# A change to a kernel

A Trainium2 kernel in raw Bass. Each change is traced through the code before it is run; then its result is given, and at the end why.

## The inputs

From the reference program:

~~~python
kernel_name = 'mk_xattn_ffn_d1_seqx_r8_15c625'
~~~

The reference program's inputs, by name, type and shape:

~~~text
x: float32 [64, 128, 128]
ctx_1024: float32 [64, 120, 128]
mask_BxS2_bf0: bool [64, 120]
L0_xattn_wq: float32 [128, 128]
L0_xattn_bq: float32 [128]
L0_xattn_wk: float32 [128, 128]
L0_xattn_bk: float32 [128]
L0_xattn_wv: float32 [128, 128]
L0_xattn_bv: float32 [128]
L0_xattn_wo: float32 [128, 128]
L0_xattn_bo: float32 [128]
L0_ffn_gate_w: float32 [128, 8]
L0_ffn_bias: float32 [8]
L0_ffn_up_w: float32 [8, 128, 512]
L0_ffn_up_b: float32 [8, 512]
L0_ffn_down_w: float32 [8, 512, 128]
L0_ffn_down_b: float32 [8, 128]
L0_ffn_sw_up: float32 [128, 512]
L0_ffn_sb_up: float32 [512]
L0_ffn_sw_down: float32 [512, 128]
L0_ffn_sb_down: float32 [128]
~~~

## The kernel

This version passes the check below. Parts that the changes do not touch are left out, as marked.

~~~python
from contextlib import ExitStack
import numpy as np
import concourse.bass as bass
from concourse import mybir
F32 = mybir.dt.float32
F32R = mybir.dt.float32r
BF16 = mybir.dt.bfloat16
U8 = mybir.dt.uint8
I32 = mybir.dt.int32
ALU = mybir.AluOpType
ACT = mybir.ActivationFunctionType
AX = mybir.AxisListType
NB, LQ, LK, D = 64, 128, 120, 128
NE, FF = 8, 512
GB = 4
NG = NB // GB
T = GB * LQ
TK = GB * LK
BIG = float(2.0 ** 100)
EPS = 1e-5
SCALE = float(1.0 / np.sqrt(8.0))
TOK = NB * LQ
NFULL = 2 * TOK // T
NHALF = NE - 1
NT = NFULL + NHALF
ROOMS = [q for h in range(NE) for q in [(h * NFULL // NE + j, False) for j in range(NFULL // NE)] + ([(h, True)] if h < NHALF else [])]
REGION = TOK + T
XROWS = NE * REGION + (NE - 1) * T
RW = 140
R_W, R_F, R_ID, R_PAD = 128, 136, 137, 138
WW = 2064
W_UPL, W_DNH, W_DNL, W_UPB, W_DNB, W_F, W_OH = 512, 1024, 1536, 2048, 2052, 2053, 2056
LATE_BATCH = {
# ... lines 34 to 41 left out
LATE_GROUP = {
# ... lines 43 to 46 left out
LATE_PORTION = {
# ... lines 48 to 52 left out
TILE_FROM = (14.7, 40.06, 45.42, 68.76, 94.58, 231.86, 246.49, 347.29, 351.04, 363.66, 377.84)
PORTIONS = ((0, 2), (2, 4), (4, 6), (6, 8), (8, 10), (10, 12), (12, 14), (14, 15), (15, 16))
NPOR = len(PORTIONS)
PORTION_OF = [p for p, (a, z) in enumerate(PORTIONS) for _ in range(a, z)]
PB = 4 * max(z - a for a, z in PORTIONS)
NRB = 4
EARLY = len(TILE_FROM) - 1
TILES = ([("shared", n) for n in range(EARLY)] + [("routed", r) for r in range(NT)]
# ... lines 61 to 63 left out
PARTS = [GB // 2 if kind == "routed" and ROOMS[r][1] else GB for kind, r in TILES]
RPARTS = PARTS[R0:R0 + NT]
FINS = [ti for ti, (kind, _) in enumerate(TILES) if kind == "shared"]
FIN_FROM, FIN_STEP, FIN_STEP_LAST = 20.0, 3.6, 2.6
NX, NP, RG, NWT, NXT, NWS, NYO, NF, NFX = 5, 8, 5, 4, 3, 7, 3, 10, 15
NFS = 5
C_ID, C_TRIL, C_PRIO, C_MJ, C_SEL, C_EPS = 0, 128, 256, 264, 268, 272
NV = 2 * NE + 1
C_BASE, C_TAU, C_TAV, C_SUB, C_EO, C_REG, C_TOK, C_PAD, C_N = 274, 282, 322, 362, 402, 420, 438, 502, 506
KB = LK // 4
HW = 9
HEAD_AT = (0, 23, 46, 96)
RANK, SCAN = 18, 5
def constants():
# ... lines 78 to 89 left out
    c[:, C_EO:C_EO + NV] = 128 * np.append(np.tile(np.arange(NE), 2), NE - 1)
    c[:, C_REG:C_REG + NV] = REGION * np.append(np.tile(np.arange(NE), 2), NE)
# ... lines 92 to 94 left out
def mask_constants():
    c = np.zeros((4, 32, 4, 128), np.float32)
    key = KB * np.arange(4)[None, :, None] + np.arange(KB)[:, None, None]
    c[:, 0:KB] = np.where(key > np.arange(128), -BIG, 0.0)
    c[:, KB] = 1.0
    one = np.zeros((4, 32, 32), np.float32)
    one[:, 0:KB, 0:KB] = np.eye(KB)
    return c.reshape(128, 512), one.reshape(128, 32)
def stage_order():
    plan = []
    end = 448.0
    def us(time, stage, n, i=0):
        plan.append((time, len(plan), stage, n, i))
    def at(slot, stage, n, i=0):
        us(7.0 * slot, stage, n, i)
    for slot, stage in ((-9, "km"), (-7.1, "zeros"), (-6.4, "masks"), (-6.3, "ids"), (-3.15, "zeros2"), (-3.1, "vis"), (-3.0, "bo")):
# ... lines 111 to 181 left out
        for (stage, i), time in zip((("er", 0), ("route", 0), ("route", 1), ("rank", 0), ("place", 0), ("route", 2)), times):
# ... lines 183 to 187 left out
    def quarter(x):
        if x < 4 * EARLY:
            ti = max(int(x // 4), 0)
            return end + TILE_FROM[ti] + (x / 4 - ti) * (TILE_FROM[ti + 1] - TILE_FROM[ti])
        ti = min(int(x // 4), len(TILES))
        rows = sum(PARTS[EARLY:ti]) + (x / 4 - ti) * (PARTS[ti] if ti < len(TILES) else GB)
        return end + TILE_FROM[EARLY] + 1.6 * rows
    for ti, (kind, n) in enumerate(TILES):
        def on(k, stage, i=0, ti=ti):
            us(quarter(4 * ti + k), stage, ti, i)
# ... lines 198 to 215 left out
    for f, ti in enumerate(FINS):
        time = done[-1] + (FIN_STEP if done[-1] < last else FIN_STEP_LAST) if f else quarter(4 * LATE0) + FIN_FROM
        time = max(time, quarter(4 * ti + 9.0))
        done.append(time)
        load = done[f - NF] + .2 if f >= NF else quarter(4 * LATE0 + 9) + .01 * f
        plan.append((done[f - NFX] + .55 if f >= NFX else quarter(4 * LATE0) - 90 + 7 * f, len(plan), "f_x", f, 0))
        plan.append((load, len(plan), "f_load", f, 0))
        plan.append((time - 2.2, len(plan), "fsum", f, 0))
        plan.append((time - .4, len(plan), "sum", f, 0))
        plan.append((time, len(plan), "fin", f, 0))
        plan.append((time + .5, len(plan), "out", f, 0))
    return [(s, n, i) for _, _, s, n, i in sorted(plan)]
EMPTIES = {"xT": ("xTs", 1), "k": ("k", 1), "q": ("q", 1), "V": ("V", 1), "A": ("max", 4), "nmT": ("nmTs", 1),
           "B": ("exp", 4), "PV": ("us", 1), "tz": ("norm", 1), "tO": ("oTs", 1), "wo": ("x1", 1), "x2T": ("x2Ts", 1), "router": ("router", 1),
           "rank": ("place", 1), "up": ("gelu", 1), "down": ("ye", 1), "t_xT": ("t_xs", 1), "yT": ("yo", 1), "sum": ("fin", 1), "bo": ("bo", 1), "vis": ("vis", 1)}
def bank_table(order):
    scores, others, table = [(i, None) for i in range(5)], [(i, None) for i in range(5, 8)], {}
    freed_by = {v: k for k, (v, _) in EMPTIES.items()}
    tiles = False
    def pool(stage):
        return scores if tiles or stage in ("A", "B") else others
    for stage, n, i in order:
# ... lines 238 to 240 left out
        if stage in EMPTIES and not (stage == "down" and i):
            table[stage, n, i] = [pool(stage).pop(0) for _ in range(EMPTIES[stage][1])]
        if stage in freed_by:
# ... lines 244 to 249 left out
def xattn_moe_kernel(nc, x, ctxT, mask, maskT, wqT, wkT, wvT, woT, bqT, bkT, bvT, bo, gate_w, gbias,
                     up_w, down_w, wtail, sw_up, sb_upT, sw_down, sb_downT, consts, causal, unit, out):
    m_dram = nc.dram_tensor("m_scratch", (NB, LK), BF16, kind="Internal").ap()
    x1_dram = nc.dram_tensor("x1_scratch", (TOK, D), F32, kind="Internal").ap()
    xs_dram = nc.dram_tensor("xs_scratch", (XROWS, RW), F32, kind="Internal").ap()
    y_dram = nc.dram_tensor("y_scratch", (2 * TOK + NT * T, D), F32, kind="Internal").ap()
    w_dram = nc.dram_tensor("w_scratch", (NE * 128, WW), F32, kind="Internal").ap()
    order = stage_order()
    bank_of = bank_table(order)
    def fin_group(f):
        return TILES[FINS[f]][1]
    with ExitStack() as ctx:
        def sb(name, shape, dt=F32):
            return ctx.enter_context(nc.sbuf_tensor(name, shape, dt))
        def sem(name):
            return ctx.enter_context(nc.semaphore(name))
        def f(ap):
            return ap.bitcast(F32)
        banks = [ctx.enter_context(nc.psum_tensor(f"bank{i}", [128, 512], F32)) for i in range(8)]
# ... lines 269 to 348 left out
        shb = sb("shb", [128, 8])
        stg_ = [x2t[:, 12, :], x2t[:, 13, :]]
        wrow = x2t[:, 8:12, :].rearrange("p a b -> p (a b)")
        wtmp = sb("wtmp", [128, 4, NE])
        ws_ = [sb(f"ws{i}", [128, 4]) for i in range(NWS)]
        ti_ = [sb(f"ti{i}", [128, 4], I32) for i in range(NWS)]
        second = sb("second", [128, 4])
        place = sb("place", [128, 4])
        am = sb("am", [128, 4])
        ar = sb("ar", [128, 4])
        gf_ = [sb(f"gf{i}", [128, T]) for i in range(2)]
        ye_ = [sb(f"ye{i}", [128, T]) for i in range(2)]
        xh_ = [sb(f"xh{i}", [128, T], F32R) for i in range(2)]
        xl_ = [sb(f"xl{i}", [128, T], F32R) for i in range(2)]
        gh_ = [sb(f"gh{i}", [128, T], F32R) for i in range(RG)]
        gl_ = [sb(f"gl{i}", [128, T], F32R) for i in range(3)]
        with ExitStack() as attention:
            def asb(name, shape, dt=F32):
                return attention.enter_context(nc.sbuf_tensor(name, shape, dt))
# ... lines 368 to 373 left out
            kT_ = [asb(f"kT{i}", [128, TK]) for i in range(3)]
        def room(name, floats, used):
            if floats > used:
                sb(name, [128, floats - used])
        ge = kblk_[0][0:1, :, :, :].rearrange("p b j k -> p (b j k)")[:, 0:NT * (NV + 1)].rearrange("p (t e) -> p t e", t=NT)
        ohe = kblk_[1][0:1, :, :, :].rearrange("p b j k -> p (b j k)")[:, 0:NT * NV].rearrange("p (t e) -> p t e", t=NT)
        pre = qblk_[0][0:1, :, :, :].rearrange("p b j k -> p (b j k)")[:, 0:NT * NV].rearrange("p (t e) -> p t e", t=NT)
        xt_ = [sb(f"xt{i}", [128, 4, RW]) for i in range(NXT)]
        wt_ = [sb("wt0", [128, WW], F32R)]
        fx_ = [sb(f"fx{i}", [128, GB, 128]) for i in range(NFX - 7)]
        room("room_k", 2 * 16 * (LK + LQ), NXT * 4 * RW + WW + (NFX - 7) * T)
        yo_ = [sb(f"yo{i}", [128, 4, 128]) for i in range(NYO)]
        fa_ = [sb(f"fa{i}", [128, GB, 128]) for i in range(NF - 8)]
        fb_ = [sb(f"fb{i}", [128, GB, 128]) for i in range(NF - 8)]
        room("room_v", 2 * 16 * 128, (NYO + 2 * NF - 16) * T)
        fx_ += [sb(f"fx{i}", [128, GB, 128]) for i in range(NFX - 7, NFX - 4)]
        fs_ = [sb(f"fs{i}", [128, GB, 128]) for i in range(NFS)]
        room("room_p", NP * 512, (NFS + 3) * T)
        wt_ += [sb(f"wt{1 + i}", [128, WW], F32R) for i in range(2)]
        room("room_r", NRB * PB * RW, 2 * WW)
        wt_.append(sb("wt3", [128, WW], F32R))
        room("room_x", NX * T, WW)
        fa_ = [f(wt_[i // 2][:, 1024 * (i % 2):1024 * (i % 2) + T]).rearrange("p (b h) -> p b h", b=GB) for i in range(8)] + fa_
        fb_ = [f(wt_[i // 2][:, 1024 * (i % 2) + T:1024 * (i % 2) + 2 * T]).rearrange("p (b h) -> p b h", b=GB) for i in range(8)] + fb_
        fx_ += [qT_[i][:, :].rearrange("p (b h) -> p b h", b=GB) for i in range(2)]
        fx_ += [xT[:, :].rearrange("p (b h) -> p b h", b=GB), xhat]
        gl_ += [sb(f"gl{i}", [128, T], F32R) for i in range(3, RG)]
        d_con, d_cau, d_qk, d_small, d_vis, d_km8, d_km, d_sh, d_wtl, d_trash = map(
            sem, ("d_con", "d_cau", "d_qk", "d_small", "d_vis", "d_km8", "d_km", "d_sh", "d_wtl", "d_trash"))
        d_x = [sem(f"d_x{i}") for i in range(NX)]
        d_cx = [sem(f"d_cx{i}") for i in range(2)]
# ... lines 405 to 407 left out
        d_qb = [sem(f"d_qb{i}") for i in range(2)]
        d_stg, d_wst, d_pad = map(sem, ("d_stg", "d_wst", "d_pad"))
        d_y = [sem(f"d_y{i}") for i in range(NYO)]
        d_sc = [sem(f"d_sc{i}") for i in range(NRB)]
        d_t = [sem(f"d_t{i}") for i in range(NXT)]
        d_wt = [sem(f"d_wt{i}") for i in range(NWT)]
        d_f = [sem(f"d_f{i}") for i in range(NF)]
        d_fx, d_fx2 = sem("d_fx"), sem("d_fx2")
        d_out, d_out0 = sem("d_out"), sem("d_out0")
        p_set, p_vz, p_kb, p_qb, p_rs1, p_rs2, p_xb, p_cut, p_wl, p_fs = map(
            sem, ("p_set", "p_vz", "p_kb", "p_qb", "p_rs1", "p_rs2", "p_xb", "p_cut", "p_wl", "p_fs"))
        v_set, v_msk, v_id, v_bob, v_km, v_vis, v_poi = map(sem, ("v_set", "v_msk", "v_id", "v_bob", "v_km", "v_vis", "v_poi"))
        v_st1, v_ag1, v_ve1, v_nb1, v_st2, v_ag2, v_ve2, v_nb2 = map(
            sem, ("v_st1", "v_ag1", "v_ve1", "v_nb1", "v_st2", "v_ag2", "v_ve2", "v_nb2"))
        v_mx, v_nh, v_nm, v_nT, v_rc, v_on, v_x1, v_z = map(
            sem, ("v_mx", "v_nh", "v_nm", "v_nT", "v_rc", "v_on", "v_x1", "v_z"))
        v_top, v_pos, v_idx, v_pad, v_bar, v_tab = map(sem, ("v_top", "v_pos", "v_idx", "v_pad", "v_bar", "v_tab"))
        v_xl, v_id2, v_wm, v_ws, v_lo, v_ye, v_yo, v_fin = map(
            sem, ("v_xl", "v_id2", "v_wm", "v_ws", "v_lo", "v_ye", "v_yo", "v_fin"))
        a_id, a_xh1, a_xT, a_K, a_Q, a_V, a_ex, a_U, a_oc, a_oT, a_xh2, a_x2T, a_er, a_wh, a_xh, a_ge, a_hi = map(
            sem, ("a_id", "a_xh1", "a_xT", "a_K", "a_Q", "a_V", "a_ex", "a_U", "a_oc", "a_oT", "a_xh2", "a_x2T", "a_er", "a_wh", "a_xh", "a_ge", "a_hi"))
        m_vis, m_bo, m_xT, m_K, m_Q, m_V, m_A, m_nT, m_B, m_PV, m_tz, m_tO, m_wo, m_x2T, m_rt, m_rk = map(
            sem, ("m_vis", "m_bo", "m_xT", "m_K", "m_Q", "m_V", "m_A", "m_nT", "m_B", "m_PV", "m_tz", "m_tO", "m_wo", "m_x2T", "m_rt", "m_rk"))
        m_tx, m_up, m_dn, m_yT, m_fs = map(sem, ("m_tx", "m_up", "m_dn", "m_yT", "m_fs"))
        def scattered(p):
            return 16 * sum(2 * GB * (z - a) for q, (a, z) in enumerate(PORTIONS) if q < p and q % NRB == p % NRB)
        def sent(r):
            return 16 * sum(RPARTS[r % NYO:r + 1:NYO])
        block = ctx.enter_context(nc.Block())
        @block.sync
        def _(e):
            def load_x(n):
                e.dma_start(x_[n % NX][:, :, :], x[GB * n:GB * n + GB].rearrange("b q d -> q b d")).then_inc(d_x[n % NX], 16)
            def load_m(n):
                for g in range(4):
                    e.dma_start(mrow_[n % 2][32 * g + KB:32 * g + KB + 1, :, :, :],
                                m_dram[GB * n:GB * n + GB].rearrange("b (c k) -> b c k", c=4).unsqueeze(0)).then_inc(d_m[n % 2], 16)
            def load_ctx(n):
                e.dma_start(cx_[n % 2][:, :], ctxT[:, TK * n:TK * n + TK]).then_inc(d_cx[n % 2], 16)
# ... lines 447 to 465 left out
            def set_up():
                load_m(1)
                e.dma_start(shb[:, 0:4], sb_upT).then_inc(d_sh, 16)
                e.dma_start(shb[:, 4:5], sb_downT).then_inc(d_sh, 16)
                e.dma_start(w_dram[:, W_UPB:WW], wtail).then_inc(d_wtl, 16)
                e.wait_ge(v_set, 1)
                for r in range(NE - 1):
                    e.dma_start(xs_dram[NE * REGION + T * r:NE * REGION + T * r + T].rearrange("(p c) w -> p c w", c=4),
                                padc[:, :, :]).then_inc(d_trash, 16)
            for stage, n, i in order:
# ... lines 476 to 522 left out
                elif stage == "t_load":
# ... lines 524 to 535 left out
                    N = PARTS[n]
                    e.dma_start(xt_[r % NXT][:, 0:N, :],
                                xs_dram[bass.ds(row, LQ * N)].rearrange("(p c) w -> p c w", c=N)).then_inc(d_t[r % NXT], 16)
                elif stage == "t_loadw":
                    r = TILES[n][1]
                    if r == 0:
                        e.wait_ge(d_wst, 16 * NE)
                        e.wait_ge(d_wtl, 16)
                        e.wait_ge(a_xh2, GB * NG)
                        for q in range(NX):
                            e.wait_ge(d_x1[q], 16 * ((NG - 1 - q) // NX + 1))
                    if r >= NWT:
                        e.wait_ge(v_ye, n - NWT + 1)
                    row = e.value_load(tab[0:1, NT + r:NT + r + 1], min_val=0, max_val=128 * (NE - 1))
                    e.dma_start(f(wt_[r % NWT][:, :]), w_dram[bass.ds(row, 128)]).then_inc(d_wt[r % NWT], 16)
                elif stage == "f_x":
                    ff, g = n, fin_group(n)
                    if ff == 0:
# ... lines 554 to 556 left out
                        for r in range(NX):
                            e.wait_ge(d_x1[r], 16 * ((NG - 1 - r) // NX + 1))
                    rows = x1_dram[T * g:T * g + T].rearrange("(b q) d -> q b d", b=GB)
                    if ff < NFX:
                        e.dma_start(fx_[ff][:, :, :], rows).then_inc(d_fx, 16)
                    else:
                        e.wait_ge(d_out0, 16 * (NG - NFX))
                        e.dma_start(fx_[ff - NFX][:, :, :], rows).then_inc(d_fx2, 16)
                elif stage == "f_load":
                    ff, g = n, fin_group(n)
                    if ff == 0:
                        for q in range(NYO):
                            e.wait_ge(d_y[q], sent(NT - 1 - (NT - 1 - q) % NYO))
                    if ff == 0:
                        e.wait_ge(v_ye, R0 + NT)
                    if ff >= NF:
                        e.wait_ge(p_fs, ff - NF + 1)
                    for c, dst in enumerate((fa_, fb_)):
                        e.dma_start(dst[ff % NF][:, :, :], y_dram[TOK * c + T * g:TOK * c + T * g + T]
                                    .rearrange("(b q) d -> q b d", b=GB)).then_inc(d_f[ff % NF], 16)
                elif stage == "out":
                    ff, g = n, fin_group(n)
                    e.wait_ge(v_fin, 7 * (ff + 1))
                    e.dma_start(out[GB * g:GB * g + GB].rearrange("b q d -> q b d"), fx_[ff % NFX][:, :, :]).then_inc(d_out0 if ff < NG - NFX else d_out, 16)
            e.wait_ge(d_out0, 16 * (NG - NFX))
            e.wait_ge(d_out, 16 * NFX)
        @block.scalar
        def _(e):
            e.wait_ge(d_con, 16)
            e.activation(identb[:, :], ident, ACT.Copy).then_inc(a_id, 1)
            for stage, n, i in order:
                k = 4 * n + i
                if stage == "w_split":
# ... lines 590 to 592 left out
                    e.wait_ge(d_stg, 32 * (n + 1))
                    e.activation(hi[:, 0:FF], stg_[0], ACT.Copy).then_inc(a_wh, 1)
                    e.activation(hi[:, W_DNH:W_DNH + FF], stg_[1], ACT.Copy).then_inc(a_wh, 1)
                elif stage == "xhat":
                    e.wait_ge(v_nb1, n + 1)
                    e.wait_ge(m_xT, n)
                    for b in range(GB):
                        e.activation(xhat[:, b, :], x_[n % NX][:, b, :], ACT.Identity, scale=rstd_[n % 2][:, b:b + 1],
                                     bias=nb_[n % 2][:, b:b + 1]).then_inc(a_xh1, 1)
                elif stage == "xTs":
                    bk = banks[bank_of["xT", n, 0][0][0]]
                    e.wait_ge(m_xT, n + 1)
                    e.wait_ge(m_Q, n)
                    e.activation(xT[:, :], bk[:, :], ACT.Copy).then_inc(a_xT, 1)
                elif stage == "k":
                    bk = banks[bank_of["k", n, 0][0][0]]
                    if n == 0:
                        e.wait_ge(d_qk, 64)
                    e.wait_ge(m_K, n + 1)
                    e.wait_ge(m_B, 16 * max(n - 2, 0))
                    e.activation(kT_[n % 3][:, :], bk[:, 0:TK], ACT.Identity, bias=bqk[:, 1:2]).then_inc(a_K, 1)
                elif stage == "q":
                    bk = banks[bank_of["q", n, 0][0][0]]
                    e.wait_ge(m_Q, n + 1)
                    e.wait_ge(m_A, 16 * max(n - 1, 0))
                    if n > 1:
                        e.wait_ge(d_qb[n % 2], 64 * (n // 2))
                    e.activation(qT_[n % 2][:, :], bk[:, :], ACT.Identity, bias=bqk[:, 0:1]).then_inc(a_Q, 1)
                elif stage == "V":
                    bk = banks[bank_of["V", n, 0][0][0]]
                    e.wait_ge(m_V, n + 1)
                    e.wait_ge(p_vz, 4)
                    e.wait_ge(m_PV, 4 * max(n - 1, 0))
                    e.activation(vm_[n % 2][0:LK, :, :, :].rearrange("p b g (j s) -> p (b g j) s", s=32)[:, :, 0:8],
                                 bk[0:LK, :].rearrange("p (h d) -> p h d", d=8), ACT.Copy).then_inc(a_V, 1)
                elif stage == "us":
                    t = GB * n + i
# ... lines 630 to 642 left out
                elif stage == "exp":
                    t = GB * n + i // 2
                    for g in (2 * (i % 2), 2 * (i % 2) + 1):
# ... lines 646 to 652 left out
                        e.activation(prob[u % NP][0:LK, :], banks[bi][0:LK, :], ACT.Exp, scale=sc[0:LK, 0:1],
                                     bias=padb[0:LK, t:t + 1]).then_inc(a_ex, 1)
                elif stage == "xh2":
                    p = PORTION_OF[n]
# ... lines 657 to 660 left out
                    for b in range(GB):
                        e.activation(x2r_[p % NRB][:, a + b, 0:128], x_[n % NX][:, b, :], ACT.Identity, scale=rstd2_[n % 2][:, b:b + 1],
                                     bias=nb2_[n % 2][:, b:b + 1]).then_inc(a_xh2, 1)
                elif stage == "x2Ts":
                    bk = banks[bank_of["x2T", n, 0][0][0]]
                    e.wait_ge(m_x2T, n + 1)
                    if n == 8:
                        e.wait_ge(d_wst, 16 * NE)
                        e.wait_ge(p_wl, 2 * (NE + 1))
                    e.activation(x2t[:, n, :], bk[:, :], ACT.Copy).then_inc(a_x2T, 1)
                elif stage == "er":
                    a, z = GB * PORTIONS[n][0], GB * PORTIONS[n][1]
                    e.wait_ge(v_z, PORTIONS[n][1])
                    e.activation(er[:, a:z, :], er[:, a:z, :], ACT.Exp, scale=-1.0).then_inc(a_er, 1)
                elif stage == "t_xs":
                    if n > 1:
# ... lines 677 to 681 left out
                    else:
                        e.wait_ge(a_x2T, r + 1)
                        src = x2t[:, r, :]
                    e.activation(xh_[n % 2][:, 0:LQ * PARTS[n]], src, ACT.Copy).then_inc(a_xh, 1)
                elif stage == "gelu":
                    e.wait_ge(m_up, k + 1)
# ... lines 688 to 692 left out
                    bias = f(wt_[r % NWT][:, W_UPB + i:W_UPB + i + 1]) if kind == "routed" else shb[:, i:i + 1]
                    w = LQ * PARTS[n]
                    e.activation(gf_[k % 2][:, 0:w], banks[bank_of["up", n, i][0][0]][:, 0:w], ACT.Gelu, bias=bias).then_inc(a_ge, 1)
                elif stage == "hi":
                    e.wait_ge(a_ge, k + 1)
                    if k >= RG:
                        e.wait_ge(m_dn, k - RG + 1)
                    w = LQ * PARTS[n]
                    e.activation(gh_[k % RG][:, 0:w], gf_[k % 2][:, 0:w], ACT.Copy).then_inc(a_hi, 1)
        @block.vector
        def _(e):
            def layer_norm_stats(n, src, stats, agg, var, s_st, s_ag, s_ve, s_rs, s_nb):
                e.wait_ge(s_nb, n)
                for b in range(GB):
                    e.bn_stats(stats[:, b, :], src[:, b, :]).then_inc(s_st, 1)
                e.wait_ge(s_st, 4 * (n + 1))
                for b in range(GB):
                    e.bn_aggr(agg[:, b, :], stats[:, b, :]).then_inc(s_ag, 1)
                e.wait_ge(s_ag, 4 * (n + 1))
                e.wait_ge(s_rs, n)
                e.tensor_scalar(var[:, :], agg[:, :, 1], EPS, None, ALU.add).then_inc(s_ve, 1)
            for stage, n, i in order:
                t = GB * n + i
                k = 4 * n + i
                if stage == "max":
                    t = GB * n + i // 2
                    for g in (2 * (i % 2), 2 * (i % 2) + 1):
# ... lines 720 to 722 left out
                        e.tensor_reduce(nm[:, g, i // 2, :], bk[:, 0:480].rearrange("p (j k) -> p j k", j=4),
                                        AX.X, ALU.max, negate=True).then_inc(v_mx, 1)
                elif stage == "km":
                    e.wait_ge(d_km8, 16)
                    e.tensor_scalar(km[:, :], km8[:, :].bitcast(U8), -BIG, None, ALU.mult).then_inc(v_km, 1)
                elif stage == "masks":
                    e.wait_ge(d_cau, 32)
# ... lines 730 to 732 left out
                elif stage == "ids":
                    e.wait_ge(d_con, 16)
                    e.tensor_copy(trilb[:, :], con[:, C_TRIL:C_TRIL + 128]).then_inc(v_id, 1)
                    e.tensor_copy(selb[:, :, :], con[:, C_SEL:C_SEL + 4].unsqueeze(2).to_broadcast([128, GB, LK])).then_inc(v_id, 1)
                    e.wait_ge(p_set, 5)
                    e.tensor_copy(padc[:, :, R_ID], con[:, C_PAD:C_PAD + 4]).then_inc(v_set, 1)
                elif stage == "vis":
                    e.wait_ge(d_vis, 16)
                    e.tensor_scalar(vis[0:LK, :], visu[0:LK, :], -1.0, 1.0, ALU.mult, ALU.add).then_inc(v_vis, 1)
                    bk = banks[bank_of["vis", 0, 0][0][0]]
                    e.wait_ge(m_vis, 1)
                    e.tensor_reduce(pt_[:, 0:1], bk[:, 64:128], AX.X, ALU.add).then_inc(v_poi, 1)
                    e.tensor_scalar(pz[:, :], bk[:, 0:64], 0.0, 3e38, ALU.is_equal, ALU.mult).then_inc(v_poi, 1)
                    e.wait_ge(v_poi, 2)
                    e.tensor_scalar(pt_[:, 1:2], pt_[:, 0:1], 0.0, None, ALU.is_gt).then_inc(v_poi, 1)
                    e.wait_ge(v_poi, 3)
                    e.tensor_scalar(pt_[:, 0:1], pt_[:, 1:2], -1.0, 1.0, ALU.mult, ALU.add).then_inc(v_poi, 1)
                    e.tensor_scalar(sc[:, :], pt_[:, 1:2], SCALE, None, ALU.mult).then_inc(v_poi, 1)
                    e.tensor_scalar(poison, pz[:, :], pt_[:, 1:2], 10.0, ALU.mult, ALU.mult).then_inc(v_poi, 1)
# ... lines 752 to 810 left out
                elif stage == "route":
                    a, z = GB * PORTIONS[n][0], GB * PORTIONS[n][1]
                    N = z - a
                    r0 = RANK * n
                    def bc(v):
                        return v[:, 0:N].unsqueeze(2).to_broadcast([128, N, NE])
                    prio = con[:, C_PRIO:C_PRIO + 8].unsqueeze(1).to_broadcast([128, N, NE])
                    S1, S2, EQ, M = s1[:, 0:N, :], s2[:, 0:N, :], eq[:, 0:N, :], Mb[:, 0:N, :]
                    def first_of(at, src, m, pm, hot):
                        e.wait_ge(v_top, r0 + at)
                        e.tensor_reduce(m[:, 0:N], src, AX.X, ALU.max).then_inc(v_top, 1)
                        e.wait_ge(v_top, r0 + at + 1)
                        e.tensor_tensor(EQ, src, bc(m), ALU.is_equal).then_inc(v_top, 1)
                        e.wait_ge(v_top, r0 + at + 2)
                        e.tensor_tensor(EQ, EQ, prio, ALU.mult).then_inc(v_top, 1)
                        e.wait_ge(v_top, r0 + at + 3)
                        e.tensor_reduce(pm[:, 0:N], EQ, AX.X, ALU.max).then_inc(v_top, 1)
                        e.wait_ge(v_top, r0 + at + 4)
                        e.tensor_tensor(oh[:, hot, 0:N, :], EQ, bc(pm), ALU.is_equal).then_inc(v_top, 1)
# ... lines 830 to 860 left out
                elif stage == "place":
                    a, z = GB * PORTIONS[n][0], GB * PORTIONS[n][1]
                    N = z - a
# ... lines 864 to 939 left out
                elif stage == "t_w":
# ... lines 941 to 944 left out
                    N = PARTS[n]
                    rows = xt_[r % NXT][:, 0:N, :]
                    e.tensor_tensor(wtmp[:, 0:N, :], rows[:, :, R_W:R_W + 8],
                                    f(wt_[r % NWT][:, W_OH:W_OH + 8]).unsqueeze(1).to_broadcast([128, N, NE]), ALU.mult).then_inc(v_wm, 1)
                    e.tensor_scalar(second[:, 0:N], rows[:, :, R_F], f(wt_[r % NWT][:, W_F:W_F + 1]), float(TOK),
                                    ALU.not_equal, ALU.mult).then_inc(v_wm, 1)
                    e.scalar_tensor_tensor(out=place[:, 0:N], in0=rows[:, :, R_PAD], scalar=float(T * r), in1=rows[:, :, R_ID],
                                           op0=ALU.mult, op1=ALU.add).then_inc(v_wm, 1)
                    e.wait_ge(v_wm, 3 * (r + 1))
                    if r >= NWS:
                        e.wait_ge(v_yo, r - NWS + 1)
                        e.wait_ge(d_y[(r - NWS) % NYO], sent(r - NWS))
                    e.tensor_tensor(ti_[r % NWS][:, 0:N], place[:, 0:N], second[:, 0:N], ALU.add).then_inc(v_id2, 1)
                    e.tensor_reduce(ws_[r % NWS][:, 0:N], wtmp[:, 0:N, :], AX.X, ALU.add).then_inc(v_ws, 1)
                elif stage == "lo":
                    e.wait_ge(a_hi, k + 1)
                    if k == 3:
                        e.wait_ge(m_B, 4 * NB)
# ... lines 963 to 966 left out
                elif stage == "ye":
# ... lines 968 to 970 left out
                    if kind == "routed":
                        if r > 1:
                            e.wait_ge(m_yT, r - 1)
                        w = LQ * PARTS[n]
                        e.tensor_scalar(ye_[r % 2][:, 0:w], bk[:, 0:w], f(wt_[r % NWT][:, W_DNB:W_DNB + 1]), None, ALU.add).then_inc(v_ye, 1)
                    else:
                        e.tensor_scalar(x2t[:, r, :], bk[:, :], shb[:, 4:5], 0.1, ALU.add, ALU.mult).then_inc(v_ye, 1)
                elif stage == "yo":
                    r = TILES[n][1]
                    N = PARTS[n]
                    bk = banks[bank_of["yT", n, 0][0][0]][:, 0:128 * N].rearrange("p (c h) -> p c h", c=N)
                    e.wait_ge(m_yT, r + 1)
                    if r == 0:
                        e.wait_ge(m_PV, NB)
                    if r >= NYO:
                        e.wait_ge(d_y[r % NYO], sent(r - NYO))
                    e.wait_ge(v_ws, r + 1)
                    e.tensor_tensor(yo_[r % NYO][:, 0:N, :], bk, ws_[r % NWS][:, 0:N].unsqueeze(2).to_broadcast([128, N, 128]),
                                    ALU.mult).then_inc(v_yo, 1)
                elif stage == "fin":
                    ff = n
                    bk = banks[bank_of["sum", n, 0][0][0]][:, :].rearrange("p (b h) -> p b h", b=GB)
                    fx = fx_[ff % NFX]
                    e.wait_ge(m_fs, ff + 1)
                    if ff < NFX:
                        e.wait_ge(d_fx, 16 * NFX)
                    else:
                        e.wait_ge(d_fx2, 16 * (NG - NFX))
                    e.wait_ge(v_fin, 7 * ff)
                    e.tensor_reduce(am[:, :], bk, AX.X, ALU.max, apply_absolute_value=True).then_inc(v_fin, 1)
                    e.wait_ge(v_fin, 7 * ff + 1)
                    e.tensor_scalar(am[:, :], am[:, :], 1e-6, None, ALU.add).then_inc(v_fin, 1)
                    e.wait_ge(v_fin, 7 * ff + 2)
                    e.reciprocal(ar[:, :], am[:, :]).then_inc(v_fin, 1)
                    e.wait_ge(v_fin, 7 * ff + 3)
                    for b in range(GB):
                        e.scalar_tensor_tensor(out=fx[:, b, :], in0=bk[:, b, :], scalar=ar[:, b:b + 1], in1=fx[:, b, :],
                                               op0=ALU.mult, op1=ALU.add).then_inc(v_fin, 1)
        @block.gpsimd
        def _(e):
            e.memset(onesb[:, :], 1.0).then_inc(p_set, 1)
            e.memset(nhalf[:, :], -0.5).then_inc(p_set, 1)
            e.memset(padc[:, :, :], 0.0).then_inc(p_set, 1)
            e.wait_ge(p_set, 3)
            e.memset(padc[:, :, R_F:R_F + 1], -1.0).then_inc(p_set, 1)
            e.memset(padc[:, :, R_PAD:R_PAD + 1], 1.0).then_inc(p_set, 1)
            e.memset(cA[:, 0:NE], 0.0).then_inc(p_set, 1)
            e.memset(cB[:, 0:NE], 0.0).then_inc(p_set, 1)
            e.memset(cC[:, 0:NE], 0.0).then_inc(p_set, 1)
            e.memset(cum[:, 0:1], 0.0).then_inc(p_set, 1)
            e.memset(cum[:, NV:NV + 1], 1e6).then_inc(p_set, 1)
            e.memset(kblk_[0][:, :, :, :], 0.0).then_inc(p_kb, 1)
            for stage, n, i in order:
                t = GB * n + i
                k = 4 * n + i
                if stage == "w_split":
                    row = wsh if n == NE else wrow.bitcast(F32R)
                    e.wait_ge(a_wh, 2 * n + 1)
                    e.tensor_tensor(row[:, W_UPL:W_UPL + FF], stg_[0], f(row[:, 0:FF]), ALU.subtract).then_inc(p_wl, 1)
                    e.wait_ge(a_wh, 2 * n + 2)
                    e.tensor_tensor(row[:, W_DNL:W_DNL + FF], stg_[1], f(row[:, W_DNH:W_DNH + FF]), ALU.subtract).then_inc(p_wl, 1)
                elif stage in ("zeros", "zeros2"):
                    q = int(stage == "zeros2")
                    if q == 0:
                        e.wait_ge(v_msk, 3)
                        e.wait_ge(v_id, 2)
                    else:
                        e.memset(kblk_[1][:, :, :, :], 0.0).then_inc(p_kb, 1)
                    e.memset(qblk_[q][:, :, :, :], 0.0).then_inc(p_qb, 1)
                    e.memset(vm_[q][:, :, :, :], 0.0).then_inc(p_vz, 1)
                    e.wait_ge(p_vz, 2 * q + 1)
                    e.memset(vm_[q][:, :, :, :].rearrange("p b g (j s) -> p (b g j) s", s=32)[:, :, 8:9], 1.0).then_inc(p_vz, 1)
                    for q in range(NRB if q else 0):
                        e.memset(x2r_[q][:, :, R_W:RW], 0.0).then_inc(p_set, 1)
                elif stage == "rs1":
                    e.wait_ge(v_ve1, n + 1)
                    if n > 1:
                        e.wait_ge(a_xh1, 4 * (n - 1))
                    e.tensor_tensor(rstd_[n % 2][:, :], ve[:, :], nhalf[:, :], ALU.pow).then_inc(p_rs1, 1)
                elif stage == "xb":
                    e.wait_ge(a_xh1, 4 * (n + 1))
                    e.wait_ge(v_bob, 1)
                    e.tensor_tensor(x_[n % NX][:, :, :], x_[n % NX][:, :, :], bob[:, :].unsqueeze(1).to_broadcast([128, GB, 128]),
                                    ALU.add).then_inc(p_xb, 1)
                elif stage == "B":
                    for g in range(4):
                        u = 4 * t + g
                        pv = prob[u % NP][0:LK, :].rearrange("p (j q) -> p j q", j=4)
                        e.wait_ge(a_ex, u + 1)
                        e.affine_select(out=pv, in_=pv, compare_op=ALU.is_ge, fill=0.0, base=0, pattern=[[0, 4], [1, 128]],
                                        channel_multiplier=-1).then_inc(p_cut, 1)
                elif stage == "rs2":
                    e.wait_ge(v_ve2, n + 1)
                    if n > 1:
                        e.wait_ge(a_xh2, 4 * (n - 1))
                    e.tensor_tensor(rstd2_[n % 2][:, :], ve2[:, :], nhalf[:, :], ALU.pow).then_inc(p_rs2, 1)
                elif stage == "scatter":
                    rows, idx = x2r_[n % NRB], idx_[n % NRB]
                    if i == 0:
                        e.wait_ge(v_pos, SCAN * (n + 1))
                        e.wait_ge(v_top, RANK * (n + 1))
                        e.wait_ge(v_idx, 2 * (n + 1))
                        e.wait_ge(a_xh2, GB * PORTIONS[n][1])
                    for c in range(2):
                        e.indirect_dma_start(xs_dram, bass.IndirectOffsetOnAxis(ap=idx[:, c, i:i + 1], axis=0), rows[:, i, :],
                                             None).then_inc(d_sc[n % NRB], 16)
                elif stage == "send":
                    r = TILES[n][1]
                    e.wait_ge(v_yo, r + 1)
                    e.wait_ge(v_id2, r + 1)
                    for c in range(PARTS[n]):
                        e.indirect_dma_start(y_dram, bass.IndirectOffsetOnAxis(ap=ti_[r % NWS][:, c:c + 1], axis=0),
                                             yo_[r % NYO][:, c, :], None).then_inc(d_y[r % NYO], 16)
                elif stage == "fsum":
                    e.wait_ge(d_f[n % NF], 32 * (n // NF + 1))
                    e.wait_ge(m_fs, max(n - NFS + 1, 0))
                    e.tensor_tensor(fs_[n % NFS][:, :, :], fa_[n % NF][:, :, :], fb_[n % NF][:, :, :], ALU.add).then_inc(p_fs, 1)
        @block.tensor
        def _(e):
            def emptied(had):
                if had is None:
                    return
                stage, n, i, g = had
                t = GB * n + i
                if stage == "vis":
                    e.wait_ge(v_poi, 2)
                elif stage == "bo":
                    e.wait_ge(v_bob, 1)
                elif stage == "xT":
                    e.wait_ge(a_xT, n + 1)
                elif stage == "k":
                    e.wait_ge(a_K, n + 1)
                elif stage == "q":
                    e.wait_ge(a_Q, n + 1)
                elif stage == "V":
                    e.wait_ge(a_V, n + 1)
                elif stage == "A":
                    e.wait_ge(v_mx, 4 * t + g + 1)
                elif stage == "nmT":
                    e.wait_ge(v_nT, n + 1)
                elif stage == "B":
                    e.wait_ge(a_ex, 4 * t + g + 1)
                elif stage == "PV":
                    e.wait_ge(a_U, t + 1)
                elif stage == "tz":
                    e.wait_ge(v_on, t + 1)
                elif stage == "tO":
                    e.wait_ge(a_oT, t + 1)
                elif stage == "wo":
                    e.wait_ge(v_x1, t + 1)
                elif stage == "x2T":
                    e.wait_ge(a_x2T, n + 1)
                elif stage == "router":
                    e.wait_ge(v_z, n + 1)
                elif stage == "rank":
                    e.wait_ge(v_pos, SCAN * n + 2)
                elif stage == "up":
                    e.wait_ge(a_ge, 4 * n + i + 1)
                elif stage == "down":
                    e.wait_ge(v_ye, n + 1)
                elif stage == "t_xT":
                    e.wait_ge(v_xl, n + 1)
                elif stage == "yT":
                    e.wait_ge(v_yo, TILES[n][1] + 1)
                elif stage == "sum":
                    e.wait_ge(v_fin, 7 * (n + 1))
            def take(stage, n, i):
                (b, had), = bank_of[stage, n, i]
                emptied(had)
                return banks[b]
            e.wait_ge(d_con, 16)
            for stage, n, i in order:
                t = GB * n + i
                k = 4 * n + i
                if stage == "vis":
                    bk = take(stage, n, i)
                    e.wait_ge(v_vis, 1)
                    e.wait_ge(v_id, 1)
                    e.wait_ge(p_set, 1)
                    e.matmul(bk[:, 0:64], trilb[0:LK, :], vis[0:LK, :], start=True, stop=True)
                    e.matmul(bk[:, 64:128], onesb[0:LK, :], vis[0:LK, :], start=True, stop=True, skip_group_check=True).then_inc(m_vis, 1)
# ... lines 1152 to 1155 left out
                elif stage == "xT":
                    bk = take(stage, n, i)
                    e.wait_ge(a_xh1, 4 * (n + 1))
                    for b in range(GB):
                        ins = e.transpose(bk[:, 128 * b:128 * b + 128], xhat[:, b, :], ident)
                    ins.then_inc(m_xT, 1)
                elif stage == "k":
                    bk = take(stage, n, i)
# ... lines 1164 to 1167 left out
                elif stage == "q":
                    bk = take(stage, n, i)
                    e.wait_ge(a_xT, n + 1)
                    e.matmul(bk[:, :], wq[:, :], xT[:, :], start=True, stop=True).then_inc(m_Q, 1)
                elif stage == "V":
                    bk = take(stage, n, i)
                    e.wait_ge(d_cx[n % 2], 16 * (n // 2 + 1))
                    for b in range(GB):
                        ins = e.matmul(bk[0:LK, 128 * b:128 * b + 128], cx_[n % 2][:, LK * b:LK * b + LK], wv[:, :],
                                       start=True, stop=True, skip_group_check=True)
                    ins.then_inc(m_V, 1)
                elif stage == "A":
                    if t == 0:
# ... lines 1181 to 1258 left out
                elif stage == "rank":
                    bk = take(stage, n, i)
                    N = GB * (PORTIONS[n][1] - PORTIONS[n][0])
                    M = Mb[:, 0:N, :].rearrange("p b e -> p (b e)")
# ... lines 1263 to 1317 left out
def kernel(**inputs):
    import concourse.bacc as bacc
    from concourse.bass_utils import run_bass_kernel_spmd
    def a(name):
        return np.asarray(inputs[name])
    def c(v):
        return np.ascontiguousarray(v)
# ... lines 1325 to 1359 left out
    for name, v in arrays.items():
        feeds[f"in_{name}"] = v
        args.append(nc.dram_tensor(f"in_{name}", v.shape, mybir.dt.from_np(v.dtype), kind="ExternalInput").ap())
    args.append(nc.dram_tensor("out_0", (NB, LQ, D), F32, kind="ExternalOutput").ap())
# ... lines 1364 to 1367 left out
~~~

## The check

Each version is built for the chip and then run in the instruction-level simulator with its race detector on. The run must end, and the outputs must be finite and agree with the reference within bounds. A version can fail by a data race, a semaphore race, a deadlock, NaN or inf, wrong values, a read of memory that it has not written, or a refusal by the build. The simulator fills memory that was never written with NaN and refuses most reads of bytes that still belong to an earlier tile.

## Change 1, to the kernel above

~~~diff
--- before.py
+++ after.py
@@ -223,6 +223,8 @@
         plan.append((time - 2.2, len(plan), "fsum", f, 0))
         plan.append((time - .4, len(plan), "sum", f, 0))
         plan.append((time, len(plan), "fin", f, 0))
+        plan.append((time + .2, len(plan), "fmul", f, 0))
+        plan.append((time + .4, len(plan), "fadd", f, 0))
         plan.append((time + .5, len(plan), "out", f, 0))
     return [(s, n, i) for _, _, s, n, i in sorted(plan)]
 EMPTIES = {"xT": ("xTs", 1), "k": ("k", 1), "q": ("q", 1), "V": ("V", 1), "A": ("max", 4), "nmT": ("nmTs", 1),
@@ -355,7 +357,7 @@
         second = sb("second", [128, 4])
         place = sb("place", [128, 4])
         am = sb("am", [128, 4])
-        ar = sb("ar", [128, 4])
+        ar_ = [sb(f"ar{i}", [128, 4]) for i in range(2)]
         gf_ = [sb(f"gf{i}", [128, T]) for i in range(2)]
         ye_ = [sb(f"ye{i}", [128, T]) for i in range(2)]
         xh_ = [sb(f"xh{i}", [128, T], F32R) for i in range(2)]
@@ -414,8 +416,8 @@
         d_f = [sem(f"d_f{i}") for i in range(NF)]
         d_fx, d_fx2 = sem("d_fx"), sem("d_fx2")
         d_out, d_out0 = sem("d_out"), sem("d_out0")
-        p_set, p_vz, p_kb, p_qb, p_rs1, p_rs2, p_xb, p_cut, p_wl, p_fs = map(
-            sem, ("p_set", "p_vz", "p_kb", "p_qb", "p_rs1", "p_rs2", "p_xb", "p_cut", "p_wl", "p_fs"))
+        p_set, p_vz, p_kb, p_qb, p_rs1, p_rs2, p_xb, p_cut, p_wl, p_fs, p_fin = map(
+            sem, ("p_set", "p_vz", "p_kb", "p_qb", "p_rs1", "p_rs2", "p_xb", "p_cut", "p_wl", "p_fs", "p_fin"))
         v_set, v_msk, v_id, v_bob, v_km, v_vis, v_poi = map(sem, ("v_set", "v_msk", "v_id", "v_bob", "v_km", "v_vis", "v_poi"))
         v_st1, v_ag1, v_ve1, v_nb1, v_st2, v_ag2, v_ve2, v_nb2 = map(
             sem, ("v_st1", "v_ag1", "v_ve1", "v_nb1", "v_st2", "v_ag2", "v_ve2", "v_nb2"))
@@ -424,8 +426,8 @@
         v_top, v_pos, v_idx, v_pad, v_bar, v_tab = map(sem, ("v_top", "v_pos", "v_idx", "v_pad", "v_bar", "v_tab"))
         v_xl, v_id2, v_wm, v_ws, v_lo, v_ye, v_yo, v_fin = map(
             sem, ("v_xl", "v_id2", "v_wm", "v_ws", "v_lo", "v_ye", "v_yo", "v_fin"))
-        a_id, a_xh1, a_xT, a_K, a_Q, a_V, a_ex, a_U, a_oc, a_oT, a_xh2, a_x2T, a_er, a_wh, a_xh, a_ge, a_hi = map(
-            sem, ("a_id", "a_xh1", "a_xT", "a_K", "a_Q", "a_V", "a_ex", "a_U", "a_oc", "a_oT", "a_xh2", "a_x2T", "a_er", "a_wh", "a_xh", "a_ge", "a_hi"))
+        a_id, a_xh1, a_xT, a_K, a_Q, a_V, a_ex, a_U, a_oc, a_oT, a_xh2, a_x2T, a_er, a_wh, a_xh, a_ge, a_hi, a_fm = map(
+            sem, ("a_id", "a_xh1", "a_xT", "a_K", "a_Q", "a_V", "a_ex", "a_U", "a_oc", "a_oT", "a_xh2", "a_x2T", "a_er", "a_wh", "a_xh", "a_ge", "a_hi", "a_fm"))
         m_vis, m_bo, m_xT, m_K, m_Q, m_V, m_A, m_nT, m_B, m_PV, m_tz, m_tO, m_wo, m_x2T, m_rt, m_rk = map(
             sem, ("m_vis", "m_bo", "m_xT", "m_K", "m_Q", "m_V", "m_A", "m_nT", "m_B", "m_PV", "m_tz", "m_tO", "m_wo", "m_x2T", "m_rt", "m_rk"))
         m_tx, m_up, m_dn, m_yT, m_fs = map(sem, ("m_tx", "m_up", "m_dn", "m_yT", "m_fs"))
@@ -576,7 +578,7 @@
                                     .rearrange("(b q) d -> q b d", b=GB)).then_inc(d_f[ff % NF], 16)
                 elif stage == "out":
                     ff, g = n, fin_group(n)
-                    e.wait_ge(v_fin, 7 * (ff + 1))
+                    e.wait_ge(p_fin, ff + 1)
                     e.dma_start(out[GB * g:GB * g + GB].rearrange("b q d -> q b d"), fx_[ff % NFX][:, :, :]).then_inc(d_out0 if ff < NG - NFX else d_out, 16)
             e.wait_ge(d_out0, 16 * (NG - NFX))
             e.wait_ge(d_out, 16 * NFX)
@@ -699,6 +701,17 @@
                         e.wait_ge(m_dn, k - RG + 1)
                     w = LQ * PARTS[n]
                     e.activation(gh_[k % RG][:, 0:w], gf_[k % 2][:, 0:w], ACT.Copy).then_inc(a_hi, 1)
+                elif stage == "fmul":
+                    ff = n
+                    bk = banks[bank_of["sum", n, 0][0][0]][:, :]
+                    if ff == 0:
+                        e.wait_ge(m_yT, NT)
+                    e.wait_ge(v_fin, 3 * ff + 3)
+                    e.wait_ge(p_fin, max(ff - 1, 0))
+                    for b in range(GB):
+                        ins = e.activation(ye_[ff % 2][:, 128 * b:128 * b + 128], bk[:, 128 * b:128 * b + 128], ACT.Identity,
+                                           scale=ar_[ff % 2][:, b:b + 1])
+                    ins.then_inc(a_fm, 1)
         @block.vector
         def _(e):
             def layer_norm_stats(n, src, stats, agg, var, s_st, s_ag, s_ve, s_rs, s_nb):
@@ -990,22 +1003,14 @@
                 elif stage == "fin":
                     ff = n
                     bk = banks[bank_of["sum", n, 0][0][0]][:, :].rearrange("p (b h) -> p b h", b=GB)
-                    fx = fx_[ff % NFX]
                     e.wait_ge(m_fs, ff + 1)
-                    if ff < NFX:
-                        e.wait_ge(d_fx, 16 * NFX)
-                    else:
-                        e.wait_ge(d_fx2, 16 * (NG - NFX))
-                    e.wait_ge(v_fin, 7 * ff)
+                    e.wait_ge(v_fin, 3 * ff)
                     e.tensor_reduce(am[:, :], bk, AX.X, ALU.max, apply_absolute_value=True).then_inc(v_fin, 1)
-                    e.wait_ge(v_fin, 7 * ff + 1)
+                    e.wait_ge(v_fin, 3 * ff + 1)
                     e.tensor_scalar(am[:, :], am[:, :], 1e-6, None, ALU.add).then_inc(v_fin, 1)
-                    e.wait_ge(v_fin, 7 * ff + 2)
-                    e.reciprocal(ar[:, :], am[:, :]).then_inc(v_fin, 1)
-                    e.wait_ge(v_fin, 7 * ff + 3)
-                    for b in range(GB):
-                        e.scalar_tensor_tensor(out=fx[:, b, :], in0=bk[:, b, :], scalar=ar[:, b:b + 1], in1=fx[:, b, :],
-                                               op0=ALU.mult, op1=ALU.add).then_inc(v_fin, 1)
+                    e.wait_ge(v_fin, 3 * ff + 2)
+                    e.wait_ge(a_fm, max(ff - 1, 0))
+                    e.reciprocal(ar_[ff % 2][:, :], am[:, :]).then_inc(v_fin, 1)
         @block.gpsimd
         def _(e):
             e.memset(onesb[:, :], 1.0).then_inc(p_set, 1)
@@ -1035,6 +1040,7 @@
                         e.wait_ge(v_msk, 3)
                         e.wait_ge(v_id, 2)
                     else:
+                        e.wait_ge(v_poi, 8)
                         e.memset(kblk_[1][:, :, :, :], 0.0).then_inc(p_kb, 1)
                     e.memset(qblk_[q][:, :, :, :], 0.0).then_inc(p_qb, 1)
                     e.memset(vm_[q][:, :, :, :], 0.0).then_inc(p_vz, 1)
@@ -1085,6 +1091,16 @@
                     e.wait_ge(d_f[n % NF], 32 * (n // NF + 1))
                     e.wait_ge(m_fs, max(n - NFS + 1, 0))
                     e.tensor_tensor(fs_[n % NFS][:, :, :], fa_[n % NF][:, :, :], fb_[n % NF][:, :, :], ALU.add).then_inc(p_fs, 1)
+                elif stage == "fadd":
+                    ff = n
+                    fx = fx_[ff % NFX]
+                    e.wait_ge(a_fm, ff + 1)
+                    if ff < NFX:
+                        e.wait_ge(d_fx, 16 * NFX)
+                    else:
+                        e.wait_ge(d_fx2, 16 * (NG - NFX))
+                    e.tensor_tensor(fx[:, :, :], ye_[ff % 2][:, :].rearrange("p (b h) -> p b h", b=GB), fx[:, :, :],
+                                    ALU.add).then_inc(p_fin, 1)
         @block.tensor
         def _(e):
             def emptied(had):
@@ -1133,7 +1149,7 @@
                 elif stage == "yT":
                     e.wait_ge(v_yo, TILES[n][1] + 1)
                 elif stage == "sum":
-                    e.wait_ge(v_fin, 7 * (n + 1))
+                    e.wait_ge(a_fm, n + 1)
             def take(stage, n, i):
                 (b, had), = bank_of[stage, n, i]
                 emptied(had)
~~~

### Trace

1. The diff, in order.
- `stage_order`: adds "fmul" at `time + .2` and "fadd" at `time + .4`, between "fin" and "out".
- Buffers: `ar` becomes `ar_[0..1]`, each [128, 4].
- Semaphores: adds `p_fin` and `a_fm`.
- sync "out": waits `p_fin >= ff + 1` instead of `v_fin >= 7(ff+1)`.
- scalar "fmul": four activations from the "sum" bank into `ye_[ff % 2]`, scaled by `ar_[ff % 2]`, one `a_fm`.
- vector "fin": keeps three instructions, `v_fin` at three per trip; the `d_fx`/`d_fx2` waits and four fused operations leave.
- gpsimd "zeros2": adds `wait_ge(v_poi, 8)`.
- gpsimd "fadd": `fx += ye_[ff % 2]`, one `p_fin`.
- tensor `emptied`: "sum" waits `a_fm >= n + 1`.

2. `v_fin` counts. Trip 0: waits 0, 1, 2, and ends at 3; "fmul" 0 waits 3. Trip 7: starts at 21, waits 22 and 23, ends at 24; "fmul" 7 waits 3*7+3 = 24. Trip 15: starts at 45, ends at 48; "fmul" waits 48. The printed users of the old factor 7 (out, fin, emptied) are all changed. Omitted lines show no hunk.

3. `am`: can the reduce of trip ff+1 overwrite it while the reciprocal still reads? `wait_ge(v_fin, 3 * ff)` at the next trip needs the previous reciprocal's increment. Closed. In the trip, the add waits for the reduce and the reciprocal waits for the add.

4. `ar_`: trip 2 writes slot 0 after `a_fm >= 1`, so "fmul" 0 is complete. Trip 15 writes slot 1 after `a_fm >= 14`, covering "fmul" 13, the last reader of slot 1. Trips 0 and 1 wait for 0 on fresh slots. "fmul" reads only after the reciprocal's increment.

5. Does one `a_fm` on the last of four activations cover the first three? The Trainium skill on PSUM calls the ScalarE queue strict FIFO, and an increment on an engine instruction a completion signal. FIFO issue alone would be thin evidence of completion order. The simulator's view shows in single-producer waits of the passing code: tensor waits `p_set >= 1` for `onesb` although more memsets raise `p_set` at once, and `v_id >= 1` for `trilb` with a second copy behind it. Those waits mean something only if one engine's increments arrive in instruction order. The last activation's completion then stands behind the three before it, and none of the four reads another's output. The multiplication is therefore covered.

6. `ye_` passes from the routed tiles to the tail. Its old writer is vector "ye", its old reader the tensor "yT" transposes. "fmul" 0 waits `m_yT >= NT`. NFULL = 2*8192/512 = 32, NHALF = 7, NT = 39. "yo" waits `m_yT >= r + 1`, so 39 is the count after the last routed tile. Shared tiles write `x2t`, not `ye_`. Later trips stand behind trip 0 on the same queue. A half tile leaves columns 256..511 untouched, yet "fmul" writes all four blocks of 128 before "fadd" reads 512.

7. `ye_` reuse inside the tail. "fmul" 2 waits `p_fin >= 1`, so "fadd" 0 has read slot 0. "fmul" 15 waits `p_fin >= 14`, so "fadd" 13 is complete. "fadd" ff waits `a_fm >= ff + 1` before it reads. Both directions hold.

8. The PSUM bank. Tensor writes, then `m_fs >= ff + 1` gates the vector reduce; "fmul" waits for the reciprocal, so the reduce is over before ScalarE reads. That matters because the Trainium skill on PSUM reports a collision even for ScalarE and VectorE reads of one bank. The next writer calls `take`, which now waits `a_fm >= n + 1`, after both readers.

9. `bank_table` still frees the bank at "fin", by the printed `EMPTIES` entry. Could a taker fall between "fin" and "fmul" and make tensor wait on a later stage? The window is 0.2. The next "sum" is at least 2.6 - .4 = 2.2 after "fin". Another stage could take the bank there, but a cycle also needs a scalar consumer of that stage's result before "fmul". The pool's append and part of the stage times are left out, so this remains only a narrow possibility.

10. `fx_`. "fadd" takes over both load waits: 16*15 = 240 on `d_fx` for ff 0..14, and 16*1 on `d_fx2` for ff 15. Trip 15 uses slot 0; its load waits `d_out0 >= 16`, the "out" of trip 0, which waited `p_fin >= 1`. The second load follows the add and the store of the first use. "out" 15 waits `p_fin >= 16`, the final count. Vector no longer touches `fx`, so the waits that left it guard nothing there. The aliases over `qT_`, `xT` and `xhat` are filled by the same loads, whose gates are unchanged.

11. Operand rules. GpSimd has no PSUM access; "fadd" has `ye_` and `fx`, both SBUF. ScalarE reads fp32 PSUM and writes fp32 SBUF, with a [128, 1] scale as in "xhat". The omitted bias has a precedent in `er` (Exp with scale only). Values: `bk * ar`, then plus `fx`, in fp32, differs from the fused form by roundings only. `ye_` viewed as p, b, h matches `fx`, 4 by 128. The added `ar_` buffer holds 16 bytes per partition; the total cannot be formed.

12. Cycles in the tail. These new waits point backwards in `order`: "fmul" ff to "fin" ff and "fadd" ff-2; "fin" ff to "fmul" ff-2; "fadd" ff to "fmul" ff; "out" ff to "fadd" ff. A "fsum" may sort just before "fadd" at a step of 2.6; it waits for loads and `m_fs`, neither of which needs that "fadd". `m_yT >= NT` was already implied: "f_load" 0 waits for every send, hence for every transpose.

13. `v_poi >= 8` in "zeros2". Printed increments in "vis": reduce 1, `pz` 2, `is_gt` 3, `pt_` 4, `sc` 5, `poison` 6. The next lines, from 752, are left out, so whether 8 is reached is not shown. The stage breaks off right after `poison`, with `padb` still to be formed, so two more are plausible.

14. Can "vis" finish without "zeros2"? In `order` "zeros2" (-3.15) precedes "vis" (-3.1), so this wait points forward. "vis" needs `d_vis`, `m_vis`, `v_vis`, `v_id` and `p_set >= 1`; the last comes from the gpsimd preamble. The printed gpsimd program issues no load of `visu`. A cycle needs a vector or tensor stage before "vis" that wants gpsimd work after "zeros2", for instance scalar "V" wanting `p_vz >= 4` and tensor waiting on it. The gap is 0.35 µs; the early stage times are omitted. No printed line makes such a cycle.

15. Weighing. The tail handoffs close on both slots and on the last trip. The riskiest new access is the "fmul" write into `ye_`, closed by `e.wait_ge(m_yT, NT)` and `e.wait_ge(p_fin, max(ff - 1, 0))`. What remains is the forward wait on `v_poi`, a hang if its count or the early order disagrees. The forecast is a pass, with deadlock as the main alternative.

Verdict before the run: it passes the check (chance of passing: 82 in 100).

### Result

The version passed the check.

## Why change 1 passed

A near version failed with a data race:

~~~text
PsumBankConflict: PSUM bank conflict (core 0): Activation READ(bank7) and the earlier DVE READ(bank7) both use PSUM bank 7, partitions 0-31, and nothing orders them: the earlier instruction is DVE instruction #1649 and engine Activation is only synchronized with DVE instructions through #1648.
[cut]
~~~

From that version to this one (the hunks that bear on the fault; 5 others are left out):

~~~diff
--- before.py
+++ after.py
@@ -707,9 +704,12 @@
                 elif stage == "fmul":
                     ff = n
-                    bk = banks[bank_of["sum", n, 0][0][0]][:, :].rearrange("p (b h) -> p b h", b=GB)
-                    e.wait_ge(v_fin, 4 * ff + 3)
+                    bk = banks[bank_of["sum", n, 0][0][0]][:, :]
+                    if ff == 0:
+                        e.wait_ge(m_yT, NT)
+                    e.wait_ge(v_fin, 3 * ff + 3)
                     e.wait_ge(p_fin, max(ff - 1, 0))
-                    for b in range(1, GB):
-                        ins = e.activation(fm_[ff % 2][:, b - 1, :], bk[:, b, :], ACT.Identity, scale=ar_[ff % 2][:, b:b + 1])
+                    for b in range(GB):
+                        ins = e.activation(ye_[ff % 2][:, 128 * b:128 * b + 128], bk[:, 128 * b:128 * b + 128], ACT.Identity,
+                                           scale=ar_[ff % 2][:, b:b + 1])
                     ins.then_inc(a_fm, 1)
         @block.vector
@@ -1004,20 +1004,12 @@
                     ff = n
                     bk = banks[bank_of["sum", n, 0][0][0]][:, :].rearrange("p (b h) -> p b h", b=GB)
-                    fx = fx_[ff % NFX]
                     e.wait_ge(m_fs, ff + 1)
-                    if ff < NFX:
-                        e.wait_ge(d_fx, 16 * NFX)
-                    else:
-                        e.wait_ge(d_fx2, 16 * (NG - NFX))
-                    e.wait_ge(v_fin, 4 * ff)
+                    e.wait_ge(v_fin, 3 * ff)
                     e.tensor_reduce(am[:, :], bk, AX.X, ALU.max, apply_absolute_value=True).then_inc(v_fin, 1)
-                    e.wait_ge(v_fin, 4 * ff + 1)
+                    e.wait_ge(v_fin, 3 * ff + 1)
                     e.tensor_scalar(am[:, :], am[:, :], 1e-6, None, ALU.add).then_inc(v_fin, 1)
-                    e.wait_ge(v_fin, 4 * ff + 2)
+                    e.wait_ge(v_fin, 3 * ff + 2)
                     e.wait_ge(a_fm, max(ff - 1, 0))
                     e.reciprocal(ar_[ff % 2][:, :], am[:, :]).then_inc(v_fin, 1)
-                    e.wait_ge(v_fin, 4 * ff + 3)
-                    e.scalar_tensor_tensor(out=fx[:, 0, :], in0=bk[:, 0, :], scalar=ar_[ff % 2][:, 0:1], in1=fx[:, 0, :],
-                                           op0=ALU.mult, op1=ALU.add).then_inc(v_fin, 1)
         @block.gpsimd
         def _(e):
~~~

The easiest place to break is the "sum" bank, now read by two engines: the vector `tensor_reduce` of "fin" and the scalar activations of "fmul". `e.wait_ge(v_fin, 3 * ff + 3)` keeps them apart. The third increment of a trip is the reciprocal's. The reciprocal stands behind the `am` add, and that add behind the reduce, so no vector read of the bank remains after it.

The near version had a fourth vector instruction after the reciprocal, a `scalar_tensor_tensor` with `in0=bk[:, 0, :]`. Its "fmul" waited only for `4 * ff + 3`, the reciprocal. Likely #1648 is a reciprocal and #1649 that read; the message prints the ids, bank 7, partitions 0-31 and that both engines read, but not which stage each instruction belongs to. Different blocks did not help. The rule, from the message and the Trainium skill on PSUM, is that reads by two engines of one bank and 32-partition quadrant must be ordered.

This version removes the fourth instruction. ScalarE multiplies all four blocks, GpSimd adds them in SBUF, and tensor reuses the bank after `a_fm >= n + 1`. The borrowed `ye_` is safe through `m_yT >= NT` and `p_fin >= ff - 1`.

The trace in hindsight. The forecast was right. Step 8 decided it: the reduce is over before ScalarE reads, and the bank is handed on only after `a_fm`. It also named the read-against-read collision that the near version met. Steps 4, 6, 7 and 10 close the `ar_`, `ye_` and `fx_` handoffs, and their counts agree with the code: 39, 14, 240 and 16.

Steps 9, 13 and 14 rested partly on left-out lines. The pass settles them for the simulator: `v_poi` does reach 8 after the six printed increments, the forward wait of "zeros2" closes no cycle, and freeing the bank at "fin" in `bank_table` causes no deadlock. The chip is not run.

To carry over. When part of a PSUM consumer moves to another engine and the new reader comes after the old one, check that the semaphore count the new reader waits for lies after the old engine's last access to that bank and 32-partition quadrant, even if both only read and use different columns.
